# A change to a kernel

A Trainium2 kernel in raw Bass. Each change is traced through the code before it is run; then its result is given, and at the end why.

## The inputs

From the reference program:

~~~python
kernel_name = 'mk_flamingo_gated_d1_seqx_r4_1e1a6c'
~~~

The reference program's inputs, by name, type and shape:

~~~text
x: float32 [8, 256, 512]
ctx_2048: float32 [8, 256, 512]
g_xattn: float32 [1]
g_ffn: float32 [1]
L0_xattn_theta_w: float32 [128, 256]
L0_xattn_theta_b: float32 [128]
L0_xattn_phi_w: float32 [128, 256]
L0_xattn_phi_b: float32 [128]
L0_xattn_g_w: float32 [128, 256]
L0_xattn_g_b: float32 [128]
L0_xattn_ln_gamma: float32 [128, 512]
L0_xattn_ln_beta: float32 [128, 512]
L0_xattn_out_w: float32 [256, 128]
L0_xattn_out_b: float32 [256]
L0_ffn_w1: float32 [2048, 512]
L0_ffn_w2: float32 [2048, 512]
L0_ffn_w3: float32 [512, 2048]
~~~

## The kernel

This version passes the check below. Parts that the changes do not touch are left out, as marked.

~~~python
from contextlib import ExitStack
import concourse.bass as bass
from concourse import mybir
F32 = mybir.dt.float32
BF16 = mybir.dt.bfloat16
F32R = mybir.dt.float32r
ALU = mybir.AluOpType
ACT = mybir.ActivationFunctionType
AX_X = mybir.AxisListType.X
P = 128
ROUND = 1.5 * 2.0 ** 23
LN_EPS = 1e-5
RMS_EPS = 1e-6
QUANT_EPS = 1e-5
QMAX = 127.0
class Tally:
    def __init__(self, sem):
        self.sem, self.n = sem, 0
    def inc(self, ins):
        ins.then_inc(self.sem, 1)
        self.n += 1
    def wait(self, eng):
        eng.wait_ge(self.sem, self.n)
def gated_cross_attention_bitffn(nc, x, ctx_in, pack_a, pack_b, pack_c, w1t, w2t, w3t, out):
    B, D, T = x.shape
    L = pack_b.shape[1] // 4
    FF = w1t.shape[1]
    DH = D // P
    TC = T // P
    NT = B * DH
    NU = NT // 2
    KI = T // P
    KF = FF // P
    FC = FF // 512
    WCOLS = KI * FF
    WCH = WCOLS // 4
    WP = WCOLS // 8
    HF = FF // 2
# ... lines 39 to 44 left out
    with ExitStack() as ctx:
        def sb(name, shape, dt=F32):
            return ctx.enter_context(nc.sbuf_tensor(name, shape, dt))
        def ps(name, shape, dt=F32):
            return ctx.enter_context(nc.psum_tensor(name, shape, dt))
        def sem(name):
            return ctx.enter_context(nc.semaphore(name))
        stage = sb("stage", [P, 2 * WCOLS])
        wq = sb("wq", [P, 3 * WCOLS], BF16)
        x2 = sb("x2", [P, NT * T])
        c_sb = sb("c_sb", [P, 2, DH, T])
        xn = sb("xn", [P, DH, T])
        th = sb("th", [P, 2, T], F32R)
# ... lines 58 to 63 left out
        spill = nc.dram_tensor("spill", [P, TC * 3 * P], F32, kind="Internal").ap()
# ... lines 65 to 112 left out
        def turned_h(t):
            if t >= NT - 2:
                return (gs, probT)[t - (NT - 2)][:, :, :].rearrange("p a t -> p (a t)").bitcast(BF16)
            return hT[t % 2]
        xo = [stage[:, 4 * WP + k * T:4 * WP + (k + 1) * T] for k in range(2)]
        def result(t):
            return c_sb[:, 1, t - (NT - 2)] if t >= NT - 2 else xo[t % 2]
        junk = xn[:, :, :].rearrange("p h t -> p (h t)")
        banks = [ps(f"bank{n}", [P, 512]) for n in range(8)]
        b_th, b_ph, b_g, b_tx, b_st = banks[0], banks[1], banks[2], banks[3], banks[7]
        b_pt = [banks[4], banks[5]]
        def b_turn(i, c):
            return banks[2] if (i, c) == (B - 1, 2) else banks[4] if i == B - 1 and c == 3 else b_pt[c % 2]
        def first_block(i):
            return 2 if i == 1 else 1 if 2 <= i <= B - 3 else TC
        def by_blocks(i):
            return first_block(i) < TC
        def turn_no(i, c):
            return c + sum(first_block(j) for j in range(i))
        def block_no(i):
            return sum(TC - first_block(j) for j in range(i + 1))
        def turned_p(i, c):
            if c >= first_block(i):
                n = TC - first_block(i)
                return placed[:, 0:TC * n * P].rearrange("s (q k c r) -> s k q c r", q=4, k=n, c=TC)[:, c - first_block(i)]
            return c_sb[:, 0, 0] if (i, c) == (B - 1, 2) else probT[:, 0] if i == B - 1 and c == 3 else probT[:, c % 2]
        def b_sc(i, c):
            return banks[(4, 5, 6, 2)[c] if i == 0 else (0, 1, 4 if by_blocks(i - 1) else 0, 2)[c]]
        b_total = banks[6]
        def b_out(i, o):
            if i < B - 2:
                return (banks[5], banks[6])[o]
            return ((banks[2], banks[6]), (banks[6], banks[2]))[i - (B - 2)][o]
        b_dn = [banks[3], banks[7]]
        b_last = [banks[7], banks[0]]
        def b_down(t):
            return banks[6] if t == NT - 2 else b_dn[t % 2]
        pair0, pair1, pair2 = (banks[0], banks[1]), (banks[2], banks[6]), (banks[4], banks[5])
        def up_banks(n):
            if n < 8:
                return (pair0, pair2, pair0, pair2, pair0, pair1, pair2, pair0)[n]
            return (pair2, pair0, pair1)[(n - 8) % 3]
        (pa_loaded, pb_loaded, gw_loaded, pc_loaded, xa_loaded, ca_loaded, ident_made, gates_ready, xvar_ready, xrstd_ready, xn_ready, cb_made,
         xc_made, proj_done, th_ready, ph_ready, g_ready, thl_ready, phl_ready, sc_done, smax_ready, exp_done, rsum_ready,
         pnorm_ready, pT_done, pT_ready, tx_done, lmean_ready, mu_done, dev_ready, var_done, txvar_ready, txrstd_ready,
         gam_done, hn_ready, z_ready, out_done, x2_ready, wabs_done, wpart_ready, wtot_done, winv_ready, wround_done,
         wq_done) = [sem(n) for n in (
            "pa_loaded", "pb_loaded", "gw_loaded", "pc_loaded", "xa_loaded", "ca_loaded", "ident_made", "gates_ready", "xvar_ready",
            "xrstd_ready", "xn_ready", "cb_made", "xc_made", "proj_done", "th_ready", "ph_ready", "g_ready", "thl_ready",
            "phl_ready", "sc_done", "smax_ready", "exp_done", "rsum_ready", "pnorm_ready", "pT_done", "pT_ready", "tx_done",
            "lmean_ready", "mu_done", "dev_ready", "var_done", "txvar_ready", "txrstd_ready", "gam_done", "hn_ready",
            "z_ready", "out_done", "x2_ready", "wabs_done", "wpart_ready", "wtot_done", "winv_ready", "wround_done",
            "wq_done")]
        x_loaded = [sem(f"x_loaded{b}") for b in range(B)]
        c_loaded = [sem(f"c_loaded{s}") for s in range(2)]
        w_loaded = [[sem(f"w_loaded{k}{c}") for c in range(4)] for k in range(2)]
        (fvar_ready, y_ready, fr_ready, fqs_ready, xq_ready, s12_ready, up1_done, up2_done,
         sil_done, hm_done, sq_done, hms_ready, hr_ready, qs_ready, hq_ready, dn_done, xo_ready, tail_a_ready, tail_q_ready,
         last_stored) = [sem(n) for n in (
            "fvar_ready", "y_ready", "fr_ready", "fqs_ready", "xq_ready", "s12_ready",
            "up1_done", "up2_done", "sil_done", "hm_done", "sq_done", "hms_ready", "hr_ready", "qs_ready", "hq_ready",
            "dn_done", "xo_ready", "tail_a_ready", "tail_q_ready", "last_stored")]
        tail_q1_ready = sem("tail_q1_ready")
        blocks_ready, blocks_out, blocks_moved = sem("blocks_ready"), sem("blocks_out"), sem("blocks_moved")
        xT_loaded = [sem(f"xT_loaded{k}") for k in range(2)]
        hT_loaded = [[sem(f"hT_loaded{k}{h}") for h in range(2)] for k in range(2)]
        xo_free = [sem(f"xo_free{k}") for k in range(2)]
        dve_chain, pool_chain = sem("dve_chain"), sem("pool_chain")
        block = ctx.enter_context(nc.Block())
        def piece(k, p, n=1):
            at = (k % 2) * WCOLS + p * WP
            return stage[:, at:at + n * WP]
        @block.sync
        def _(sp):
            def load_x(b):
                sp.dma_start(x2[:, 2 * b * T:2 * (b + 1) * T].rearrange("p (h t) -> p h t", h=DH), x_v[b])\
                    .then_inc(x_loaded[b], 16)
            def load_c(b):
                if b >= 2:
                    sp.wait_ge(xc_made, 2 * (b - 1))
                sp.dma_start(c_sb[:, b % 2], c_v[b]).then_inc(c_loaded[b % 2], 16)
            def load_weight(k, c):
                n = w_views[k].shape[1] // 4
                if k == 2:
                    sp.wait_ge(wq_done, 2 * c + 2)
                dst = stage[:, (k % 2) * WCOLS + c * WCH:(k % 2) * WCOLS + (c + 1) * WCH]
                sp.dma_start(dst.rearrange("p (k f) -> p k f", k=n), w_views[k][:, n * c:n * (c + 1), :])\
                    .then_inc(w_loaded[k % 2][c], 16)
            def send_blocks(i):
                n = TC - first_block(i)
                sp.wait_ge(blocks_ready, block_no(i))
                if i >= 2:
                    sp.wait_ge(blocks_moved, 64 * (i - 1))
                sp.dma_start(spill[:, 0:TC * n * P], blocks[:, 0:TC * n * P]).then_inc(blocks_out, 16)
            def fetch_blocks(i):
                n = TC - first_block(i)
                sp.wait_ge(blocks_out, 16 * i)
                sp.wait_ge(tx_done, i)
                for k in range(4):
                    back = spill[:, k * n * P:(k + 1) * n * P].rearrange("(q b) r -> b q r", b=32)
                    sp.dma_start(placed[32 * k:32 * (k + 1), 0:TC * n * P].rearrange("b (q r) -> b q r", q=4), back)\
                        .then_inc(blocks_moved, 16)
            sp.dma_start(x2[:, 0:T], x_v[0][:, 0]).then_inc(xa_loaded, 16)
            sp.dma_start(c_sb[:, 0, 0], c_v[0][:, 0]).then_inc(ca_loaded, 16)
            sp.dma_start(x2[:, T:2 * T], x_v[0][:, 1]).then_inc(x_loaded[0], 16)
            sp.dma_start(c_sb[:, 0, 1], c_v[0][:, 1]).then_inc(c_loaded[0], 16)
            sp.dma_start(pb[:, 0:D], pack_b[:, 0:D]).then_inc(pb_loaded, 16)
            sp.dma_start(pb[:, D:2 * D], pack_b[:, D:2 * D]).then_inc(gw_loaded, 16)
            load_x(1)
            load_c(1)
            load_weight(0, 0)
            load_weight(0, 1)
            load_x(2)
            load_weight(0, 2)
            load_weight(0, 3)
            sp.dma_start(pc[:, :], pack_c).then_inc(pc_loaded, 16)
            load_c(2)
            load_weight(1, 0)
            load_x(3)
            load_weight(1, 1)
# ... lines 233 to 257 left out
            def turn_x(u):
                sp.wait_ge(xq_ready, u + 1)
                if u >= 2:
                    sp.wait_ge(up2_done, 8 * (u - 1))
                sp.dma_start_transpose(xT[u % 2].rearrange("p (n r) -> p n r", r=P), xq).then_inc(xT_loaded[u % 2], 16)
            def turn_h(t):
                for half in range(2):
                    if t < NT - 1:
                        sp.wait_ge(hq_ready, 2 * t + half + 1)
                    else:
                        sp.wait_ge((tail_q_ready, tail_q1_ready)[half], 1)
                    if 2 <= t < NT - 2 and half == 0:
                        sp.wait_ge(dn_done, t - 1)
                    lo, hi = half * HF, (half + 1) * HF
                    sp.dma_start_transpose(turned_h(t)[:, lo:hi].rearrange("p (n r) -> p n r", r=P), hq[t % 2][:, lo:hi])\
                        .then_inc(hT_loaded[t % 2][half], 16)
            def store(t):
                sp.wait_ge(xo_ready, t + 1)
                sp.dma_start(out_v[:, t:t + 1, :], result(t).rearrange("p (k t) -> p k t", k=1))\
                    .then_inc(xo_free[t % 2], 16)
# ... lines 278 to 294 left out
        def _(pool):
            G = nc.gpsimd
            link = Tally(pool_chain)
            G.memset(avg[:, :], 1.0 / P).then_inc(ident_made, 1)
            G.memset(ident[:, :], 0.0).then_inc(ident_made, 1)
            G.memset(neghalf[:, :], -0.5).then_inc(ident_made, 1)
            G.memset(neground[:, :], -ROUND).then_inc(ident_made, 1)
            pool.wait_ge(ident_made, 4)
            G.affine_select(out=ident[:, :], in_=ident[:, :], compare_op=ALU.not_equal, fill=1.0, base=0,
                            pattern=[[-1, P]], channel_multiplier=1).then_inc(ident_made, 1)
            def power(dst, src):
                return G.tensor_tensor(dst, src, neghalf[:, 0:src.shape[1]], ALU.pow)
            def x_root(i):
                pool.wait_ge(xvar_ready, 2 * i + 2)
                pool.wait_ge(xn_ready, 2 * i)
                link.inc(G.tensor_scalar(xve[:, :], xmv[:, :, 1], LN_EPS, 1.0, ALU.add, ALU.mult))
                link.inc(G.tensor_scalar(xneg[:, :], xmv[:, :, 0], -1.0, 1.0, ALU.mult, ALU.mult))
                link.wait(pool)
                power(xrs[:, :], xve[:, :]).then_inc(xrstd_ready, 1)
            def x_norm(b):
                pool.wait_ge(xrstd_ready, b + 2)
                pool.wait_ge(proj_done, 3 * b)
                for o in range(DH):
                    G.tensor_scalar(xn[:, o], x2[:, (2 * b + o) * T:(2 * b + o + 1) * T], xneg[:, o:o + 1], xrs[:, o:o + 1],
                                    ALU.add, ALU.mult).then_inc(xn_ready, 1)
            def x_root_first():
                for o in range(DH):
                    pool.wait_ge(xvar_ready, o + 1)
                    link.inc(G.tensor_scalar(xve[:, o:o + 1], xmv[:, o, 1:2], LN_EPS, 1.0, ALU.add, ALU.mult))
                    link.wait(pool)
                    power(xrs[:, o:o + 1], xve[:, o:o + 1]).then_inc(xrstd_ready, 1)
            def tx_root(i):
                pool.wait_ge(txvar_ready, i + 1)
                power(tsc[:, 5:6], tsc[:, 4:5]).then_inc(txrstd_ready, 1)
            def normalise(i, chunks=TC):
                pool.wait_ge(rsum_ready, i + 1)
                for c in range(2 if by_blocks(i) else chunks):
                    G.tensor_scalar(prob[:, i % 2, c], prob[:, i % 2, c], rsum[:, c:c + 1], 1.0, ALU.mult, ALU.mult)\
                        .then_inc(pnorm_ready, 1)
            def gated_context(i):
                if i < 2:
                    pool.wait_ge(gates_ready, 1)
                if i == 0:
                    pool.wait_ge(xn_ready, DH)
                pool.wait_ge(proj_done, 3 * i + 1)
                for o in range(DH):
                    at = c_sb[:, i % 2, o]
                    G.tensor_scalar(at, at, biases[:, 3 + o:4 + o], tg[:, 0:1], ALU.add, ALU.mult).then_inc(cb_made, 1)
            def weight_round(k, p):
                if p == 0:
                    pool.wait_ge(winv_ready, k + 1)
                G.tensor_scalar(piece(k, p), piece(k, p), winv[:, 0:1], ROUND, ALU.mult, ALU.add).then_inc(wround_done, 1)
            def rounds(k, lo, hi):
                for p in range(lo, hi):
                    weight_round(k, p)
            def prep_root(u):
                fmv, fsc = fmv_u[:, u % 2], fsc_u[:, u % 2]
                pool.wait_ge(fvar_ready, 2 * u + 2)
                link.inc(G.tensor_scalar(fsc[:, 0], fmv[:, :, 1], LN_EPS, 1.0, ALU.add, ALU.mult))
                link.wait(pool)
                link.inc(power(fsc[:, 1], fsc[:, 0]))
                link.wait(pool)
                link.inc(G.tensor_tensor(fsc[:, 4], fmv[:, :, 1], fsc[:, 1], ALU.mult))
                link.wait(pool)
                link.inc(G.tensor_tensor(fsc[:, 5], fsc[:, 4], fsc[:, 1], ALU.mult))
                link.wait(pool)
                link.inc(G.tensor_scalar(fsc[:, 2], fsc[:, 5], RMS_EPS, 1.0, ALU.add, ALU.mult))
                link.wait(pool)
                link.inc(power(fsc[:, 3], fsc[:, 2]))
                link.wait(pool)
                G.tensor_tensor(fsc[:, 7], fsc[:, 1], fsc[:, 3], ALU.mult).then_inc(fr_ready, 1)
            def prep_quant(u):
                y, fsc = y_sb[u % 2], fsc_u[:, u % 2]
                pool.wait_ge(fqs_ready, 2 * u + 2)
                for k in range(2):
                    link.inc(G.tensor_scalar(y[:, k], y[:, k], fsc[:, 11, k:k + 1], ROUND, ALU.mult, ALU.add))
                if u >= 1:
                    pool.wait_ge(xT_loaded[(u - 1) % 2], 16 * ((u - 1) // 2 + 1))
                link.wait(pool)
                G.tensor_scalar(xq, y[:, :, :].rearrange("p k t -> p (k t)"), -ROUND, 1.0, ALU.add, ALU.mult)\
                    .then_inc(xq_ready, 1)
            def root_h(t):
                pool.wait_ge(sq_done, 2 * t + 2)
                link.inc(G.tensor_tensor(hsc[:, 1:2], ssq[:, 0:1], ssq[:, 1:2], ALU.add))
                link.wait(pool)
                hms = G.tensor_scalar(hsc[:, 2:3], hsc[:, 1:2], 1.0 / FF, RMS_EPS, ALU.mult, ALU.add)
                hms.then_inc(hms_ready, 1)
                pool.wait_ge(hms_ready, t + 1)
                if t >= 1:
                    pool.wait_ge(qs_ready, t)
                power(hsc[:, 3:4], hsc[:, 2:3]).then_inc(hr_ready, 1)
            def root_last():
                pool.wait_ge(sq_done, 2 * NT)
                link.inc(G.tensor_tensor(hsc[:, 1:2], ssq[:, 0:1], ssq[:, 1:2], ALU.add))
                link.wait(pool)
                link.inc(G.tensor_scalar(hsc[:, 7:8], hsc[:, 1:2], 1.0 / FF, RMS_EPS, ALU.mult, ALU.add))
                link.wait(pool)
                pool.wait_ge(sq_done, 2 * NT + 1)
                G.tensor_scalar(hsc[:, 2:3], ssq[:, 2:3], 1.0 / FF, hsc[:, 7:8], ALU.mult, ALU.add).then_inc(hms_ready, 1)
                pool.wait_ge(hms_ready, NT)
                pool.wait_ge(qs_ready, NT - 1)
                power(hsc[:, 3:4], hsc[:, 2:3]).then_inc(hr_ready, 1)
            def quant_h(t):
                if t < 2:
                    pool.wait_ge(pT_done, turn_no(B - 2 + t, TC))
                pool.wait_ge(qs_ready, t + 1)
                h = h_sb[t % 2]
                for half in range(2):
                    part = h[:, half * HF:(half + 1) * HF]
                    link.inc(G.tensor_scalar(part, part, hsc[:, 5:6], ROUND, ALU.mult, ALU.add))
                for half in range(2):
                    lo, hi = half * HF, (half + 1) * HF
                    if t >= 2:
                        pool.wait_ge(hT_loaded[t % 2][half], 16 * (t // 2))
                    pool.wait_ge(pool_chain, link.n - 1 + half)
                    G.tensor_scalar(hq[t % 2][:, lo:hi], h[:, lo:hi], -ROUND, 1.0, ALU.add, ALU.mult).then_inc(hq_ready, 1)
            x_root_first()
            gated_context(0)
            x_root(1)
            for i in range(1, B):
                normalise(i - 1, TC - 1 if i == 1 else TC)
                gated_context(i)
                if i + 1 < B:
                    x_root(i + 1)
                if i == 7:
                    prep_quant(0)
                if 3 <= i <= 5:
                    rounds((i - 2) // 2, 4 * (i % 2), 4 * (i % 2) + 2)
                if i >= 2:
                    tx_root(i - 2)
                if i + 1 < B:
                    x_norm(i + 1)
                if i == 6:
                    prep_root(0)
                if i == 2:
                    rounds(0, 0, 4)
                elif 3 <= i <= 5:
                    rounds((i - 2) // 2, 4 * (i % 2) + 2, 4 * (i % 2) + 4)
                elif i == 7:
                    prep_root(1)
                    rounds(2, 0, 2)
            normalise(B - 1, 2)
            rounds(2, 2, 3)
            tx_root(B - 2)
            rounds(2, 3, 4)
            prep_quant(1)
            rounds(2, 4, 6)
            tx_root(B - 1)
            rounds(2, 6, 8)
            root_h(0)
            quant_h(0)
            prep_root(2)
            for t in range(2, NT):
                u = t // 2 + 1
                root_h(t - 1)
                quant_h(t - 1)
                if t % 2 == 0 and u < NU:
                    prep_quant(u)
                if t % 2 == 1 and u + 1 < NU:
                    prep_root(u + 1)
            root_last()
        @block.scalar
        def _(act):
            A = nc.scalar
            act.dma_start(pa[:, :], pack_a).then_inc(pa_loaded, 16)
            act.wait_ge(pa_loaded, 16)
            A.activation(tg[:, :], gates, ACT.Tanh).then_inc(gates_ready, 1)
            def weight_abs(k, p, n=2):
                act.wait_ge(w_loaded[k % 2][p // 2], 16 * (k // 2 + 1))
                at = k * WCOLS + p * WP
                column = p // 2 if k else {3: 3, 4: 4, 6: 5}[p]
                A.activation(wq[:, at:at + n * WP], piece(k, p, n), ACT.Abs, accum_out=wsum[:, k, column:column + 1])\
                    .then_inc(wabs_done, n)
            def weight_sign(k, p, n=2):
                act.wait_ge(wround_done, 8 * k + p + n)
                at = k * WCOLS + p * WP
                A.activation(wq[:, at:at + n * WP], piece(k, p, n), ACT.Sign, bias=neground[:, 0:1]).then_inc(wq_done, n)
            M, S = weight_abs, weight_sign
            weight_work = {
                0: (None,) * 3,
                1: ((M, 0, 3, 1), None, (M, 0, 4)),
                2: ((M, 0, 6), None, (M, 1, 0)),
                3: ((M, 1, 2), (M, 1, 4), (M, 1, 6)),
                4: ((S, 0, 0), (S, 0, 2), (S, 0, 4)),
                5: ((S, 0, 6), (M, 2, 0), (M, 2, 2)),
                6: ((M, 2, 4), (S, 1, 0), (M, 2, 6)),
                7: ((S, 1, 2), (S, 1, 4), (S, 1, 6)),
            }
            def slot(i, n):
                if weight_work[i][n] is not None:
                    step, *what = weight_work[i][n]
                    step(*what)
            def theta_high(i):
                act.wait_ge(proj_done, 3 * i + 1)
                A.activation(th[:, 0], b_th[:, :], ACT.Identity, bias=biases[:, 0:1]).then_inc(th_ready, 1)
            def phi_high(i):
                act.wait_ge(proj_done, 3 * i + 2)
                A.activation(ph[:, 0], b_ph[:, :], ACT.Identity, bias=biases[:, 1:2]).then_inc(ph_ready, 1)
            def g_copy(i):
                act.wait_ge(proj_done, 3 * i + 3)
                A.copy(gs[:, i % 2], b_g[:, :]).then_inc(g_ready, 1)
            def relu(i):
                act.wait_ge(hn_ready, i + 1)
                A.activation(hn[:, :], hn[:, :], ACT.Relu).then_inc(z_ready, 1)
            def p_copy(i, c):
                act.wait_ge(pT_done, turn_no(i, c) + 1)
                A.copy(turned_p(i, c), b_turn(i, c)[:, :]).then_inc(pT_ready, 1)
            def exp(i, c):
                act.wait_ge(smax_ready, 4 * i + c + 1)
                A.activation(prob[:, i % 2, c], b_sc(i, c)[:, :], ACT.Exp, bias=nmax[:, c:c + 1],
                             accum_out=esum[:, c:c + 1]).then_inc(exp_done, 1)
            def normalise(i):
                act.wait_ge(rsum_ready, i + 1)
                for c in range(2 if i else 3, TC):
                    at = prob[:, i % 2, c]
                    A.activation(at, at, ACT.Copy, scale=rsum[:, c:c + 1]).then_inc(pnorm_ready, 1)
            def center(u):
                act.wait_ge(fvar_ready, 2 * u + 2)
                if u >= 2:
                    act.wait_ge(xq_ready, u - 1)
                for k in range(2):
                    A.activation(y_sb[u % 2][:, k], x2[:, (2 * u + k) * T:(2 * u + k + 1) * T], ACT.Identity, scale=-1.0,
                                 bias=fmv_u[:, u % 2, k, 0:1]).then_inc(y_ready, 1)
            def silu(t, c):
                n, u, k = 4 * t + c, t // 2, t % 2
                if c == 0 and k == 0:
                    act.wait_ge(s12_ready, 4 * u + 4)
                if n >= 3:
                    act.wait_ge(hm_done, n - 2)
                act.wait_ge(up1_done, n + 1)
                A.activation(sil[n % 3], up_banks(n)[0][:, :], ACT.Silu, scale=s12[:, u % 2, 0, k:k + 1]).then_inc(sil_done, 1)
            def square(t, half):
                act.wait_ge(hm_done, 4 * t + 2 * half + 2)
                if half == 0 and t >= 1:
                    act.wait_ge(hms_ready, t)
                if (t, half) == (1, 1):
                    act.wait_ge(sq_done, 3)
                A.activation(junk, h_sb[t % 2][:, half * HF:(half + 1) * HF], ACT.Square,
                             accum_out=ssq[:, half:half + 1]).then_inc(sq_done, 1)
            def square_last(part):
                act.wait_ge(hm_done, 4 * (NT - 1) + 3 + part)
                lo = HF + part * 512
                A.activation(junk[:, lo - HF:lo - HF + 512], h_sb[1][:, lo:lo + 512], ACT.Square,
                             accum_out=ssq[:, 1 + part:2 + part]).then_inc(sq_done, 1)
            for i in range(B):
                theta_high(i)
# ... lines 541 to 597 left out
            for t in range(2, NT):
# ... lines 599 to 605 left out
                if t < NT - 1:
                    square(t, 1)
                else:
                    square_last(0)
                    square_last(1)
                if t % 2 == 1 and u < NU:
                    center(u)
            act.wait_ge(tail_a_ready, 1)
            act.wait_ge(hT_loaded[1][0], 16 * (NU - 1))
            A.activation(hq[1][:, 0:HF], h_sb[1][:, 0:HF], ACT.Identity, bias=neground[:, 0:1]).then_inc(tail_q_ready, 1)
            act.wait_ge(xo_ready, NT + 1)
            act.dma_start(out_v[:, NT - 1, T // 2:T], result(NT - 1)[:, T // 2:T]).then_inc(last_stored, 16)
        @block.vector
        def _(dve):
            V = nc.vector
            link = Tally(dve_chain)
            def x_tile(t):
                return x2[:, t * T:(t + 1) * T]
            def x_stats(b, o):
                if b == 0:
# ... lines 626 to 633 left out
                if o == DH - 1:
                    link.wait(dve)
                    dve.wait_ge(xn_ready, 2 * b)
                    for k in range(DH):
                        V.bn_aggr(xmv[:, k], xst[:, k]).then_inc(xvar_ready, 1)
            def x_norm(b):
                dve.wait_ge(xvar_ready, 2 * b + 2)
                if b >= 1:
                    dve.wait_ge(xrstd_ready, b + 2)
                    dve.wait_ge(proj_done, 3 * b)
                for o in range(DH):
                    if b == 0:
                        dve.wait_ge(xrstd_ready, o + 1)
                    V.tensor_scalar(xn[:, o], x_tile(2 * b + o), xmv[:, o, 0:1], xrs[:, o:o + 1], ALU.subtract, ALU.mult)\
                        .then_inc(xn_ready, 1)
            def residual(b):
                for o in range(DH):
                    if b >= 2:
                        dve.wait_ge(xn_ready, 2 * b + 2)
                    dve.wait_ge(cb_made, 2 * b + o + 1)
                    V.tensor_tensor(x_tile(2 * b + o), c_sb[:, b % 2, o], x_tile(2 * b + o), ALU.add).then_inc(xc_made, 1)
            def low_part(i, dst, bank, column, high_ready, low_ready):
                dve.wait_ge(high_ready, i + 1)
                V.scalar_tensor_tensor(dst[:, 1], bank[:, :], biases[:, column:column + 1], dst[:, 0],
                                       ALU.add, ALU.subtract).then_inc(low_ready, 1)
            def row_max(i, c):
                dve.wait_ge(sc_done, 4 * i + c + 1)
                V.tensor_reduce(nmax[:, c:c + 1], b_sc(i, c)[:, :], AX_X, ALU.max, negate=True).then_inc(smax_ready, 1)
            def sum_inverse(i):
                dve.wait_ge(exp_done, 4 * i + 4)
                if i >= 1:
                    dve.wait_ge(pnorm_ready, 4 * i)
                V.reciprocal(rsum[:, :], esum[:, :]).then_inc(rsum_ready, 1)
            def turn_blocks(i, c):
                n = TC - first_block(i)
                if c == first_block(i):
                    dve.wait_ge(pnorm_ready, 4 * i + 4)
                    if i >= 2:
                        dve.wait_ge(blocks_out, 16 * (i - 1))
                V.transpose(blocks[:, 0:TC * n * P].rearrange("p (s k c r) -> p k c s r", s=4, k=n, c=TC)[:, c - first_block(i)],
                            prob[:, i % 2, :, c * P:(c + 1) * P].rearrange("p c (s r) -> p c s r", r=32))\
                    .then_inc(blocks_ready, 1)
            def tx_mean(i):
                dve.wait_ge(tx_done, i + 1)
                link.inc(V.bn_stats(tst[:, :], b_tx[:, :]))
                link.wait(dve)
                link.inc(V.bn_aggr(tmv[:, :], tst[:, :]))
                link.wait(dve)
                V.tensor_scalar(tsc[:, 0:1], tmv[:, 0:1], biases[:, 2:3], None, ALU.add).then_inc(lmean_ready, 1)
            def tx_dev(i):
                dve.wait_ge(mu_done, i + 1)
                dve.wait_ge(lmean_ready, i + 1)
                link.inc(V.tensor_scalar(tsc[:, 2:3], b_st[:, 0:1], tsc[:, 0:1], None, ALU.subtract))
                link.inc(V.tensor_scalar(tsc[:, 1:2], b_st[:, 0:1], -1.0, biases[:, 2:3], ALU.mult, ALU.add))
                dve.wait_ge(dve_chain, link.n - 1)
                V.tensor_scalar(tsc[:, 3:4], tsc[:, 2:3], tsc[:, 2:3], tmv[:, 1:2], ALU.mult, ALU.add).then_inc(dev_ready, 1)
            def tx_var(i):
                dve.wait_ge(var_done, i + 1)
                V.tensor_scalar(tsc[:, 4:5], b_st[:, 1:2], LN_EPS, None, ALU.add).then_inc(txvar_ready, 1)
            def tx_gamma(i):
                if i >= 1:
                    dve.wait_ge(out_done, 2 * i)
                link.wait(dve)
                V.scalar_tensor_tensor(hn[:, :], b_tx[:, :], tsc[:, 1:2], gam[:, :], ALU.add, ALU.mult).then_inc(gam_done, 1)
            def tx_norm(i):
                dve.wait_ge(txrstd_ready, i + 1)
                dve.wait_ge(gam_done, i + 1)
                V.scalar_tensor_tensor(hn[:, :], hn[:, :], tsc[:, 5:6], bet[:, :], ALU.mult, ALU.add).then_inc(hn_ready, 1)
            def add_out(i, o):
                dve.wait_ge(out_done, 2 * i + o + 1)
                dve.wait_ge(xc_made, 2 * i + o + 1)
                V.scalar_tensor_tensor(x_tile(2 * i + o), b_out(i, o)[:, :], tg[:, 0:1], x_tile(2 * i + o), ALU.mult, ALU.add)\
                    .then_inc(x2_ready, 1)
            def weight_abs(p):
                dve.wait_ge(w_loaded[0][p // 2], 16)
                link.inc(V.tensor_reduce(wsum[:, 0, p:p + 1], piece(0, p), AX_X, ALU.add, apply_absolute_value=True))
            def weight_part(k):
                dve.wait_ge(wabs_done, 8 * k + 5)
                link.wait(dve)
                V.tensor_reduce(wpart[:, :], wsum[:, k, 0:4 if k else 6], AX_X, ALU.add).then_inc(wpart_ready, 1)
            def weight_scale(k):
                dve.wait_ge(wtot_done, k + 1)
                link.inc(V.tensor_scalar(wmt[:, :], b_total[:, 4:5], 1.0 / WCOLS, QUANT_EPS, ALU.mult, ALU.max))
                link.wait(dve)
                if k >= 1:
                    dve.wait_ge(wround_done, 8 * k)
                V.reciprocal(winv[:, :], wmt[:, :]).then_inc(winv_ready, 1)
                link.inc(V.tensor_scalar(fk[:, k:k + 1], wmt[:, :], 1.0 / QMAX, tg[:, 1:2] if k == 2 else -1.0, ALU.mult, ALU.mult))
            def row_stats(u, k):
                dve.wait_ge(x2_ready, 2 * u + k + 1)
                link.inc(V.bn_stats(fst_u[:, u % 2, k], x_tile(2 * u + k)))
            def prep_mean(u):
                link.wait(dve)
                for k in range(2):
                    V.bn_aggr(fmv_u[:, u % 2, k], fst_u[:, u % 2, k]).then_inc(fvar_ready, 1)
            def prep_max(u, k):
                dve.wait_ge(y_ready, 2 * u + 1 + k)
                link.inc(V.tensor_reduce(fsc_u[:, u % 2, 6, k:k + 1], y_sb[u % 2][:, k], AX_X, ALU.max,
                                         apply_absolute_value=True))
            def prep_scale(u):
                fsc = fsc_u[:, u % 2]
                dve.wait_ge(fr_ready, u + 1)
                link.wait(dve)
                for k in range(2):
                    link.inc(V.tensor_scalar(fsc[:, 9, k:k + 1], fsc[:, 6, k:k + 1], fsc[:, 7, k:k + 1], QUANT_EPS,
                                             ALU.mult, ALU.max))
                link.wait(dve)
                link.inc(V.reciprocal(fsc[:, 10], fsc[:, 9]))
                link.wait(dve)
                for k in range(2):
# ... lines 744 to 749 left out
            def hmul(t, c):
                n, u, k = 4 * t + c, t // 2, t % 2
                dve.wait_ge(up2_done, n + 1)
                dve.wait_ge(sil_done, n + 1)
                if c == 0 and k == 0:
                    dve.wait_ge(s12_ready, 4 * u + 4)
                if c == 0 and t >= 2:
                    dve.wait_ge(hq_ready, 2 * (t - 1))
                V.scalar_tensor_tensor(h_sb[k][:, c * 512:(c + 1) * 512], up_banks(n)[1][:, :], s12[:, u % 2, 1, k:k + 1],
                                       sil[n % 3], ALU.mult, ALU.mult).then_inc(hm_done, 1)
            def absmax(t, half):
                dve.wait_ge(hm_done, 4 * t + 2 * half + 2)
                link.inc(V.tensor_reduce(m2[:, half:half + 1], h_sb[t % 2][:, half * HF:(half + 1) * HF], AX_X, ALU.max,
                                         apply_absolute_value=True))
            def absmax_last(part):
                dve.wait_ge(hm_done, 4 * (NT - 1) + 3 + part)
                lo = HF + part * 512
                link.inc(V.tensor_reduce(m2[:, 1 + part:2 + part], h_sb[1][:, lo:lo + 512], AX_X, ALU.max,
                                         apply_absolute_value=True))
                link.wait(dve)
                if part == 0:
                    link.inc(V.tensor_scalar(hsc[:, 8:9], m2[:, 0:1], m2[:, 1:2], None, ALU.max))
                else:
                    link.inc(V.tensor_scalar(hsc[:, 0:1], m2[:, 2:3], hsc[:, 8:9], None, ALU.max))
            def hidden_max(t):
                link.wait(dve)
                link.inc(V.tensor_scalar(hsc[:, 0:1], m2[:, 0:1], m2[:, 1:2], None, ALU.max))
            def hidden_scale(t):
                dve.wait_ge(hr_ready, t + 1)
                link.wait(dve)
                link.inc(V.tensor_scalar(hsc[:, 4:5], hsc[:, 0:1], hsc[:, 3:4], QUANT_EPS, ALU.mult, ALU.max))
                link.wait(dve)
                link.inc(V.reciprocal(hsc[:, 6:7], hsc[:, 4:5]))
                link.inc(V.tensor_scalar(dq[:, t % 4:t % 4 + 1], hsc[:, 4:5], fk[:, 2:3], None, ALU.mult))
                dve.wait_ge(dve_chain, link.n - 1)
                V.scalar_tensor_tensor(hsc[:, 5:6], hsc[:, 6:7], QMAX, hsc[:, 3:4], ALU.mult, ALU.mult).then_inc(qs_ready, 1)
            def down(t):
                dve.wait_ge(dn_done, t + 1)
                if 2 <= t < NT - 2:
                    dve.wait_ge(xo_free[t % 2], 16 * (t // 2))
                V.scalar_tensor_tensor(result(t), b_down(t)[:, :], dq[:, t % 4:t % 4 + 1], x_tile(t), ALU.mult, ALU.add)\
                    .then_inc(xo_ready, 1)
            def first_steps(i):
# ... lines 793 to 795 left out
                    x_stats(2, 0)
                low_part(i, th, b_th, 0, th_ready, thl_ready)
                if i == 0:
                    x_stats(1, 0)
                    low_part(0, ph, b_ph, 1, ph_ready, phl_ready)
                x_stats(i + 1, 1)
                if i == 1:
                    low_part(1, ph, b_ph, 1, ph_ready, phl_ready)
                    weight_abs(0)
                row_max(i, 0)
                if i == 0:
                    x_norm(1)
                else:
                    residual(1)
                row_max(i, 1)
                if i == 1:
                    weight_abs(1)
                row_max(i, 2)
                row_max(i, 3)
                if i == 0:
                    residual(0)
                else:
                    weight_abs(2)
            def third_step():
                dve.wait_ge(gates_ready, 1)
                dve.wait_ge(pc_loaded, 16)
                sum_inverse(1)
                tx_mean(0)
                x_stats(3, 0)
                low_part(2, th, b_th, 0, th_ready, thl_ready)
                for c in range(first_block(1), TC):
                    turn_blocks(1, c)
                low_part(2, ph, b_ph, 1, ph_ready, phl_ready)
                x_stats(3, 1)
                tx_dev(0)
                tx_gamma(0)
                weight_part(0)
                row_max(2, 0)
                tx_var(0)
                residual(2)
                row_max(2, 1)
                weight_scale(0)
                tx_norm(0)
                row_max(2, 2)
                row_max(2, 3)
            def later_step(i):
                weight = {4: 1, 7: 2}.get(i)
                if i + 1 < B:
                    x_stats(i + 1, 0)
                    x_stats(i + 1, 1)
                sum_inverse(i - 1)
                low_part(i, th, b_th, 0, th_ready, thl_ready)
                if i == 4:
                    row_stats(0, 0)
                elif i == 5:
                    row_stats(0, 1)
                    prep_mean(0)
                elif i == 6:
                    row_stats(1, 0)
                elif i == 7:
                    row_stats(1, 1)
                    prep_mean(1)
                for c in range(first_block(i - 1), TC):
                    turn_blocks(i - 1, c)
                low_part(i, ph, b_ph, 1, ph_ready, phl_ready)
                if weight is not None:
                    weight_scale(weight)
                tx_mean(i - 2)
                add_out(i - 3, 0)
                if i == 7:
                    prep_max(0, 0)
                    prep_max(0, 1)
                    prep_scale(0)
                tx_dev(i - 2)
                tx_gamma(i - 2)
                add_out(i - 3, 1)
                row_max(i, 0)
                tx_var(i - 2)
                residual(i)
                row_max(i, 1)
                tx_norm(i - 2)
                row_max(i, 2)
                row_max(i, 3)
                if i in (3, 6):
                    weight_part({3: 1, 6: 2}[i])
            for o in range(DH):
                x_stats(0, o)
            x_norm(0)
            for i in range(B):
                if i < 2:
                    first_steps(i)
                elif i == 2:
                    third_step()
                else:
                    later_step(i)
            sum_inverse(B - 1)
            tx_mean(B - 2)
            add_out(B - 3, 0)
            tx_dev(B - 2)
            tx_gamma(B - 2)
            add_out(B - 3, 1)
            tx_var(B - 2)
            prep_max(1, 0)
            prep_max(1, 1)
            tx_norm(B - 2)
            prep_scale(1)
            hmul(0, 0)
            tx_mean(B - 1)
            row_stats(2, 0)
            row_stats(2, 1)
            prep_mean(2)
            hmul(0, 1)
            add_out(B - 2, 0)
            tx_dev(B - 1)
            hmul(0, 2)
            add_out(B - 2, 1)
            tx_gamma(B - 1)
            tx_var(B - 1)
# ... lines 914 to 930 left out
            for t in range(2, NT):
# ... lines 932 to 951 left out
                if t == NT - 1:
                    absmax_last(0)
                    hmul(t, 3)
                    absmax_last(1)
                else:
                    hmul(t, 3)
                    absmax(t, 1)
# ... lines 959 to 965 left out
            link.wait(dve)
            V.tensor_scalar(hq[1][:, HF:], h[:, HF:], -ROUND, 1.0, ALU.add, ALU.mult).then_inc(tail_q1_ready, 1)
            down(NT - 4)
            down(NT - 3)
# ... lines 970 to 976 left out
        def _(pe):
            mm, tr = nc.tensor.matmul, nc.tensor.transpose
            def theta(i):
                if i == 0:
                    pe.wait_ge(pa_loaded, 16)
                elif i == 1:
                    pe.wait_ge(thl_ready, 1)
                else:
                    pe.wait_ge(exp_done, 4 * i - 3 if by_blocks(i - 2) else 4 * i - 1)
                if i >= 1:
                    pe.wait_ge(c_loaded[i % 2], 16 * (i // 2 + 1))
                for h in range(DH):
                    if i == 0:
                        pe.wait_ge((ca_loaded, c_loaded[0])[h], 16)
                    last = mm(b_th[:, :], theta_w[:, h], c_sb[:, i % 2, h], start=h == 0, stop=h == DH - 1)
                last.then_inc(proj_done, 1)
            def phi(i):
                if i == 0:
                    pe.wait_ge(pb_loaded, 16)
                elif i == 1:
                    pe.wait_ge(phl_ready, 1)
                elif by_blocks(i - 2):
                    pe.wait_ge(exp_done, 4 * i - 2)
                for h in range(DH):
                    if i == 0 or h == 0:
                        pe.wait_ge(xn_ready, h + 1 if i == 0 else 2 * i + 2)
                    last = mm(b_ph[:, :], phi_w[:, h], xn[:, h], start=h == 0, stop=h == DH - 1)
                last.then_inc(proj_done, 1)
            def g(i):
                if i == 0:
                    pe.wait_ge(gw_loaded, 16)
                else:
                    pe.wait_ge(exp_done, 4 * i)
                for c in range(TC):
                    for h in range(DH):
                        last = mm(b_g[:, c * P:(c + 1) * P], xn[:, h, c * P:(c + 1) * P], g_w[:, h],
                                  start=h == 0, stop=h == DH - 1)
                last.then_inc(proj_done, 1)
            def scores(i, c):
                if c == 0:
                    pe.wait_ge(thl_ready, i + 1)
                    pe.wait_ge(phl_ready, i + 1)
                elif c == 2 and i >= 1 and not by_blocks(i - 1):
                    pe.wait_ge(exp_done, 4 * i + 1)
                elif c == 3:
                    pe.wait_ge(g_ready, i + 1)
                for n, (a, b) in enumerate(((0, 0), (0, 1), (1, 0))):
                    last = mm(b_sc(i, c)[:, :], th[:, a, c * P:(c + 1) * P], ph[:, b], start=n == 0, stop=n == 2)
                last.then_inc(sc_done, 1)
            def turn_p(i, c):
# ... lines 1027 to 1030 left out
                if (i, c) == (B - 1, 2):
                    pe.wait_ge(exp_done, 4 * B)
                elif turn_no(i, c) >= 2:
                    pe.wait_ge(pT_ready, turn_no(i, c) - 1 if (i, c) != (B - 1, 3) else turn_no(i, 1))
                if c == 1 and i >= 2:
                    pe.wait_ge(x2_ready, 2 * (i - 2) + 1)
# ... lines 1037 to 1039 left out
            def values(i, c):
                if c >= first_block(i):
                    pe.wait_ge(blocks_moved, 64 * i)
                else:
                    pe.wait_ge(pT_ready, turn_no(i, c) + 1)
                if c == 0 and i >= 1:
# ... lines 1046 to 1052 left out
            def out_proj(i, o):
                if i == 0:
                    pe.wait_ge(*((pc_loaded, 16), (winv_ready, 1))[o])
                if (i, o) in ((1, 1), (4, 1)):
                    pe.wait_ge(winv_ready, 2 if i == 1 else 3)
                if i == B - 1 and o == 0:
                    pe.wait_ge(hm_done, 6)
                if o == 0 and i == B - 2:
                    pe.wait_ge(exp_done, 4 * B)
                elif i >= 1 and (o, i) != (1, B - 1):
                    pe.wait_ge(x2_ready, 2 * i if o == 1 or i == B - 1 else 2 * i - 1)
                if o == 0:
                    pe.wait_ge(z_ready, i + 1)
                mm(b_out(i, o)[:, :], out_w[:, o * P:(o + 1) * P], hn[:, :], start=True, stop=True).then_inc(out_done, 1)
            def mean_mm(i):
                pe.wait_ge(lmean_ready, i + 1)
                if i >= 1:
                    pe.wait_ge(txvar_ready, i)
                mm(b_st[:, 0:1], avg[:, :], tsc[:, 0:1], start=True, stop=True).then_inc(mu_done, 1)
            def var_mm(i):
                pe.wait_ge(dev_ready, i + 1)
                mm(b_st[:, 1:2], avg[:, :], tsc[:, 3:4], start=True, stop=True).then_inc(var_done, 1)
            def weight_total(k, i):
                pe.wait_ge(wpart_ready, k + 1)
                if i >= 4:
                    pe.wait_ge(x2_ready, 2 * (i - 3))
                mm(b_total[:, 4:5], avg[:, :], wpart[:, :], start=True, stop=True).then_inc(wtot_done, 1)
            def up(t, c):
                n = 4 * t + c
                if n == 0:
                    pe.wait_ge(exp_done, 4 * B - 1)
                    pe.wait_ge(wq_done, 16)
                elif n == 1:
                    pe.wait_ge(pT_ready, turn_no(B - 1, TC))
                elif n == 5:
                    pe.wait_ge(exp_done, 4 * B)
                    pe.wait_ge(x2_ready, 2 * (B - 1))
                elif n == 10:
                    pe.wait_ge(x2_ready, 2 * B)
                else:
                    pe.wait_ge(hm_done, {2: 1, 3: 2, 4: 3, 6: 4, 7: 5, 8: 7, 9: 8}.get(n, n - 2))
                if c == 0 and t % 2 == 0:
# ... lines 1095 to 1102 left out
            def down(t):
                if t == 0:
                    pe.wait_ge(gam_done, B)
                    pe.wait_ge(wq_done, 24)
                elif t == 1:
                    pe.wait_ge(txvar_ready, B)
                elif t == NT - 2:
                    pe.wait_ge(hm_done, 4 * NT)
                else:
                    pe.wait_ge(xo_ready, t - 1)
                for q in range(KF):
# ... lines 1114 to 1120 left out
            def down_last():
                pe.wait_ge(xo_ready, NT - 2)
                pe.wait_ge(hm_done, 4 * NT)
                for half in range(2):
                    pe.wait_ge(hT_loaded[1][half], 16 * NU)
                    for part, bank in enumerate(b_last):
                        for q in range(half * KF // 2, (half + 1) * KF // 2):
                            at = 2 * WCOLS + q * T + part * T // 2
                            last = mm(bank[:, 0:T // 2], turned_h(NT - 1)[:, q * P:(q + 1) * P], wq[:, at:at + T // 2],
                                      start=q == 0, stop=q == KF - 1)
                        if half == 1:
                            last.then_inc(dn_done, 1)
# ... lines 1133 to 1135 left out
            for i in range(B):
# ... lines 1137 to 1163 left out
                if whole:
                    turn_p(i - 1, 2)
                    values(i - 1, 1)
                elif i >= 1:
                    values(i - 1, 0)
                scores(i, 2)
                if whole:
                    turn_p(i - 1, 3)
                    values(i - 1, 2)
                elif i >= 1 and first_block(i - 1) > 1:
                    values(i - 1, 1)
                scores(i, 3)
# ... lines 1176 to 1211 left out
def kernel(**inputs):
# ... lines 1213 to 1216 left out
    def by_row(w):
        return np.transpose(np.asarray(w).reshape(P, -1, P), (2, 1, 0)).reshape(P, -1)
# ... lines 1219 to 1231 left out
    args = [nc.dram_tensor(f"{name}_dram", a.shape, mybir.dt.from_np(a.dtype), kind="ExternalInput").ap()
            for name, a in arrays.items()]
    out = nc.dram_tensor("out_dram", arrays["x"].shape, F32, kind="ExternalOutput").ap()
# ... lines 1235 to 1238 left out
~~~

## The check

Each version is built for the chip and then run in the instruction-level simulator with its race detector on. The run must end, and the outputs must be finite and agree with the reference within bounds. A version can fail by a data race, a semaphore race, a deadlock, NaN or inf, wrong values, a read of memory that it has not written, or a refusal by the build. The simulator fills memory that was never written with NaN and refuses most reads of bytes that still belong to an earlier tile.

## Change 1, to the kernel above

~~~diff
--- before.py
+++ after.py
@@ -173,6 +173,7 @@
             "up1_done", "up2_done", "sil_done", "hm_done", "sq_done", "hms_ready", "hr_ready", "qs_ready", "hq_ready",
             "dn_done", "xo_ready", "tail_a_ready", "tail_q_ready", "last_stored")]
         tail_q1_ready = sem("tail_q1_ready")
+        xd_made = {b: sem(f"xd_made{b}") for b in range(2, B)}
         blocks_ready, blocks_out, blocks_moved = sem("blocks_ready"), sem("blocks_out"), sem("blocks_moved")
         xT_loaded = [sem(f"xT_loaded{k}") for k in range(2)]
         hT_loaded = [[sem(f"hT_loaded{k}{h}") for h in range(2)] for k in range(2)]
@@ -188,8 +189,10 @@
                 sp.dma_start(x2[:, 2 * b * T:2 * (b + 1) * T].rearrange("p (h t) -> p h t", h=DH), x_v[b])\
                     .then_inc(x_loaded[b], 16)
             def load_c(b):
-                if b >= 2:
+                if 2 <= b < 4:
                     sp.wait_ge(xc_made, 2 * (b - 1))
+                elif b >= 2:
+                    sp.wait_ge(xd_made[b - 2], 16)
                 sp.dma_start(c_sb[:, b % 2], c_v[b]).then_inc(c_loaded[b % 2], 16)
             def load_weight(k, c):
                 n = w_views[k].shape[1] // 4
@@ -331,6 +334,11 @@
                 for c in range(2 if by_blocks(i) else chunks):
                     G.tensor_scalar(prob[:, i % 2, c], prob[:, i % 2, c], rsum[:, c:c + 1], 1.0, ALU.mult, ALU.mult)\
                         .then_inc(pnorm_ready, 1)
+            def add_context(b):
+                pool.wait_ge(xn_ready, 2 * b + 2)
+                pool.wait_ge(cb_made, 2 * b + 2)
+                pool.dma_start(x2[:, 2 * b * T:2 * (b + 1) * T].rearrange("p (h t) -> p h t", h=DH), c_sb[:, b % 2],
+                               accum_op=ALU.add).then_inc(xd_made[b], 16)
             def gated_context(i):
                 if i < 2:
                     pool.wait_ge(gates_ready, 1)
@@ -414,6 +422,8 @@
             for i in range(1, B):
                 normalise(i - 1, TC - 1 if i == 1 else TC)
                 gated_context(i)
+                if i >= 2:
+                    add_context(i)
                 if i + 1 < B:
                     x_root(i + 1)
                 if i == 7:
@@ -498,6 +508,8 @@
                 A.activation(hn[:, :], hn[:, :], ACT.Relu).then_inc(z_ready, 1)
             def p_copy(i, c):
                 act.wait_ge(pT_done, turn_no(i, c) + 1)
+                if (i, c) == (B - 1, 2):
+                    act.wait_ge(xd_made[B - 2], 16)
                 A.copy(turned_p(i, c), b_turn(i, c)[:, :]).then_inc(pT_ready, 1)
             def exp(i, c):
                 act.wait_ge(smax_ready, 4 * i + c + 1)
@@ -701,7 +713,10 @@
                 V.scalar_tensor_tensor(hn[:, :], hn[:, :], tsc[:, 5:6], bet[:, :], ALU.mult, ALU.add).then_inc(hn_ready, 1)
             def add_out(i, o):
                 dve.wait_ge(out_done, 2 * i + o + 1)
-                dve.wait_ge(xc_made, 2 * i + o + 1)
+                if i < 2:
+                    dve.wait_ge(xc_made, 2 * i + o + 1)
+                else:
+                    dve.wait_ge(xd_made[i], 16)
                 V.scalar_tensor_tensor(x_tile(2 * i + o), b_out(i, o)[:, :], tg[:, 0:1], x_tile(2 * i + o), ALU.mult, ALU.add)\
                     .then_inc(x2_ready, 1)
             def weight_abs(p):
@@ -832,7 +847,6 @@
                 weight_part(0)
                 row_max(2, 0)
                 tx_var(0)
-                residual(2)
                 row_max(2, 1)
                 weight_scale(0)
                 tx_norm(0)
@@ -871,7 +885,6 @@
                 add_out(i - 3, 1)
                 row_max(i, 0)
                 tx_var(i - 2)
-                residual(i)
                 row_max(i, 1)
                 tx_norm(i - 2)
                 row_max(i, 2)
~~~

### Trace

1. Hunks in order.
- `xd_made` adds semaphores for b in 2..B-1.
- `load_c` keeps `xc_made` for b = 2, 3 and uses `xd_made[b - 2]` at 16 for b >= 4.
- `add_context(b)` is a Pool DMA that adds `c_sb[:, b % 2]` into x2 tiles 2b and 2b+1. It is issued after `gated_context(i)` for i >= 2.
- `p_copy(B - 1, 2)` on ScalarE gains a wait on `xd_made[B - 2]`.
- `add_out` waits on `xc_made` for i < 2 and on `xd_made[i]` otherwise.
- `residual(2)` leaves `third_step`, and `residual(i)` leaves `later_step`.

2. Sizes. `weight_work` has keys 0..7 and is indexed by i in range(B), which fits B = 8. The two-tile pairing and `enumerate` of four banks give DH = 2, TC = 4, T = 512 and NT = 16. The new semaphores are xd_made2..7, six in all. Printed names before the change: 44 in the first tuple, 8 + 2 + 8 for loads, 20 in the second tuple, then 1 + 3 + 2 + 4 + 2 + 2, giving 96. With six more there are 102, well under the 256 that the Trainium skill gives in its overview. No SBUF tensor is added.

3. Is the DMA legal? It is issued on `pool`, both operands are F32, and both lie in SBUF. The Trainium skill's DMA page ties per-element accumulation to the GpSimd queue and bars only PSUM; no cast happens here. The destination view for b = 2 is `x2[:, 2048:3072]` seen as [128, 2, 512]; the source `c_sb[:, 0]` is [128, 2, 512]. Dim 0 carries the partitions on both sides, the later dims stay inside the row, and every destination element is named once. The shapes match and the descriptor count is small, with 4096 contiguous bytes per partition. The operands hold up.

4. Does the DMA read finished context? `gated_context(b)` increments `cb_made` once per o, so after b it stands at 2b + 2. `add_context` waits `cb_made, 2 * b + 2`: 6 for b = 2, 10 for b = 4, 16 for b = 7. Issue order on Pool alone would not make the writes visible, but this wait is on completion. Pool is the only incrementer, and the two increments of b are the last counted.

5. Is x2 settled before the accumulate? The readers of the raw tile are the statistics and `x_norm(b)`. For b >= 2 the norm runs on Pool in iteration b - 1 through `x_norm(i + 1)`, so x_norm(2) is issued at i = 1. It makes `xn_ready` 2b + 2: blocks 0 and 1 on VectorE give 4, and b = 2 gives 6. `add_context(2)` waits for 6, `add_context(7)` for 16. The norm itself waits `xrstd_ready, b + 2`, which comes from `x_root(b)` after `xvar_ready, 2 * i + 2`. The aggregates follow the statistics in VectorE code and `link.wait(dve)`. The load wait inside `x_stats` is partly left out, but that producer chain is untouched. The raw readers are therefore finished.

6. Can another access hit the x2 bytes during the read-modify-write? The skill's DMA page warns that nothing holds the bytes in between. After the accumulate, the printed users of tile 2b + o are `add_out(b, o)`, then `row_stats`, `center` and `down`. `add_out(2, 0)` comes in `later_step(5)` and now waits `xd_made[2], 16`. `add_out(5, ...)` and `add_out(6, ...)` come after the loop and wait `xd_made[5]` and `xd_made[6]`. Any call for 7 goes through the same function. `row_stats` waits `x2_ready`, and `center` waits `fvar_ready`, both downstream. No two accumulates share bytes.

7. Partial semaphore counts? Each `xd_made[b]` receives one DMA's 16 and is waited only at 16. The DMA page says the full 16 means all the data landed, and warns about sharing one semaphore between flights; here each DMA has its own. No other increment can satisfy these waits.

8. Who reuses `c_sb`? `load_c(4)` overwrites slot 0 after `xd_made[2]`; `load_c(5)` overwrites slot 1 after `xd_made[3]`; `load_c(7)` waits `xd_made[5]`. Behind each stand `cb_made` and, inside `gated_context`, `proj_done, 3 * i + 1`, so the theta matmuls are finished with the slot too. For b = 2 and 3 the waits are `xc_made` 2 and 4, and residual(0) and residual(1), both still called in `first_steps`, produce exactly 4. No printed wait asks `xc_made` for more than 4: `add_out` for i < 2 asks for at most 4.

9. Does anything else overwrite slot 0 late? `turned_p(B - 1, 2)` is `c_sb[:, 0, 0]`. The last DMA source in slot 0 is b = 6. ScalarE waits `xd_made[B - 2]`, which is xd_made[6], before its copy. This closes the write-after-read that the removed residual(6) formerly covered indirectly.

10. And slot 1? `result(14)` and `result(15)` are `c_sb[:, 1, 0]` and `c_sb[:, 1, 1]`, written by the final down steps on VectorE. The last source is b = 7. The value path for tile 14 or 15 needs add_out(7), which waits `xd_made[7]` on VectorE. The exact call is in omitted lines, but `pe.wait_ge(x2_ready, 2 * B)` at n = 10 requires both add_outs of block 7 before the late up projections and hence before `dn_done` for tile 14. The reuse is ordered.

11. Can the new Pool waits stall? At i = 2, Pool has issued x_norm(2) and gated_context(2), so both targets are met by its own earlier work. The same holds at i = 7, with x_norm(7) from i = 6. Pool therefore waits for nothing later than before. SP needs xd_made[2] for load_c(4); it comes at Pool iteration 2, which depends on block 2's theta and on rsum(1). VectorE provides sum_inverse(1) at the start of `third_step`, with no need of c(4). ScalarE needs xd_made[6] only in block 7's p_copy. No cycle appears.

12. What ordering left with the residual calls? They made VectorE wait `xn_ready, 2 * b + 2` and `cb_made`. The next `bn_aggr` into `xmv` has its own `xn_ready, 2 * b`, which for block i + 1 is 2i + 2, the same count. Residual never used `link`, so no chain number moves. Its neighbours were `tx_var` and `row_max(i, 1)`, which write tsc column 4 and nmax[:, 1]. They share no data. Buffer `junk` over xn is guarded through later PE and ScalarE work rather than by residual.

13. Arithmetic: x2 + c_sb in F32 is the same sum as the VectorE add, so `add_out` sees the same base. Gating was applied in place in `c_sb` before the DMA.

14. Overall the riskiest access is the read-modify-write on x2. It is closed before by `pool.wait_ge(xn_ready, 2 * b + 2)` and after by `dve.wait_ge(xd_made[i], 16)`. The late reuse of `c_sb[:, 0, 0]` is closed by the new ScalarE wait. What remains uncertain is the omitted code: an unseen alias or an unseen `xc_made` wait. The forecast is a pass.

Verdict before the run: it passes the check (chance of passing: 85 in 100).

### Result

The version passed the check.

## Why change 1 passed

A near version failed with a semaphore race:

~~~text
SemaphoreRace: Pool (I-353) increments semaphore 183:xd_made from 16 to 32 and is not ordered after SP (I-85)'s wait for it >= 16, which can be met by Pool (I-327) (incremented it to 16) and also by this update: on hardware the wait may pass after either.
~~~

From that version to this one:

~~~diff
--- before.py
+++ after.py
@@ -173,5 +173,6 @@
             "up1_done", "up2_done", "sil_done", "hm_done", "sq_done", "hms_ready", "hr_ready", "qs_ready", "hq_ready",
             "dn_done", "xo_ready", "tail_a_ready", "tail_q_ready", "last_stored")]
-        tail_q1_ready, xd_made = sem("tail_q1_ready"), sem("xd_made")
+        tail_q1_ready = sem("tail_q1_ready")
+        xd_made = {b: sem(f"xd_made{b}") for b in range(2, B)}
         blocks_ready, blocks_out, blocks_moved = sem("blocks_ready"), sem("blocks_out"), sem("blocks_moved")
         xT_loaded = [sem(f"xT_loaded{k}") for k in range(2)]
@@ -192,5 +193,5 @@
                     sp.wait_ge(xc_made, 2 * (b - 1))
                 elif b >= 2:
-                    sp.wait_ge(xd_made, 16 * (b - 3))
+                    sp.wait_ge(xd_made[b - 2], 16)
                 sp.dma_start(c_sb[:, b % 2], c_v[b]).then_inc(c_loaded[b % 2], 16)
             def load_weight(k, c):
@@ -338,5 +339,5 @@
                 pool.wait_ge(cb_made, 2 * b + 2)
                 pool.dma_start(x2[:, 2 * b * T:2 * (b + 1) * T].rearrange("p (h t) -> p h t", h=DH), c_sb[:, b % 2],
-                               accum_op=ALU.add).then_inc(xd_made, 16)
+                               accum_op=ALU.add).then_inc(xd_made[b], 16)
             def gated_context(i):
                 if i < 2:
@@ -508,4 +509,6 @@
             def p_copy(i, c):
                 act.wait_ge(pT_done, turn_no(i, c) + 1)
+                if (i, c) == (B - 1, 2):
+                    act.wait_ge(xd_made[B - 2], 16)
                 A.copy(turned_p(i, c), b_turn(i, c)[:, :]).then_inc(pT_ready, 1)
             def exp(i, c):
@@ -714,5 +717,5 @@
                     dve.wait_ge(xc_made, 2 * i + o + 1)
                 else:
-                    dve.wait_ge(xd_made, 16 * (i - 2 + 1))
+                    dve.wait_ge(xd_made[i], 16)
                 V.scalar_tensor_tensor(x_tile(2 * i + o), b_out(i, o)[:, :], tg[:, 0:1], x_tile(2 * i + o), ALU.mult, ALU.add)\
                     .then_inc(x2_ready, 1)
~~~

The easiest place to break is the reuse of `c_sb[:, 0]`. `load_c(4)` may overwrite it only after the accumulating DMA of block 2 has finished reading it. Here `sp.wait_ge(xd_made[b - 2], 16)` waits on a semaphore that only that one DMA increments, so 16 has one meaning.

In the near version all six DMAs shared `xd_made`, and `load_c(4)` waited for 16 * (4 - 3) = 16. The message has Pool (I-327) take the count to 16 and Pool (I-353) take it to 32, with the second not ordered after SP (I-85)'s wait. These are likely `add_context(2)`, `add_context(3)` and the wait in `load_c(4)`; the message gives no block numbers. `add_context(3)` has no wait on its predecessor's completion.

The deciding rule lies behind the message: a wait must not be one that could also be met by a later update ordered neither after the wait nor after the increments that the wait counted. The Trainium skill's DMA page gives the chip's reason. Sixteen engines add 1 each, so two DMAs in flight on one semaphore can fill a count before the first has landed. An early pass would let the load overwrite context still being read; that harm was not run.

Order on x2 itself is kept by `pool.wait_ge(xn_ready, 2 * b + 2)` before the DMA and `dve.wait_ge(xd_made[i], 16)` in `add_out`.

The trace in hindsight. The forecast was right. Step 7 decided it: one DMA per semaphore, waited for only at 16. Steps 4 to 6 and 8 to 10 close the order on x2 and `c_sb`.

Step 12 is false in "The next `bn_aggr` into `xmv`", "which for block i + 1 is 2i + 2, the same count". In `third_step` and `later_step`, `x_stats(i + 1, 1)` came before `residual(i)`. The next `bn_aggr` after it is for block i + 2, whose own wait is 2i + 4. That is a higher count, so nothing is lost.

Step 12's remark on `junk` names no line and is a guess. Step 2 cites an "`enumerate` of four banks", but the printed `enumerate(b_last)` runs over two banks; the four are indexed by c in `b_sc`. The sizes it gives still fit the code. Steps 5 and 10 lean partly on left-out lines. The pass settles, for the simulator only, the doubt about an unseen `xc_made` wait.

To carry over. When a compute step becomes a series of DMAs that can be in flight together, check for each wait whether a later DMA's increments on the same semaphore could also meet it; a semaphore for each DMA removes that ambiguity.
